# Four-phase transformer forward pass: attention, gated MLP, linear attention, routed experts

A Trainium2 kernel in raw Bass, and a series of changes to it. Each change is traced through the code, then its result is given.

The kernel runs 4096 tokens as eight groups of 512 through four phases, A to D, with one hand-written instruction stream per engine and counting semaphores between the streams. Phases B and D share one pipeline: for each chunk the tensor engine forms two products in PSUM banks, the scalar engine applies the activation, the vector engine multiplies the two, and a high part `hh` and a low part `hl` feed the down product. Both `hid` and its split parts have two slots that alternate by chunk, and `pre_ready`, `up_ready`, `act_done`, `hid_ready`, `hid_hi`, `hid_lo` and `down_done` count chunks. Between chunks, slot functions on the tensor, scalar and vector engines carry the normalisation of the next group (`front`) and the residual updates (`result_turn`, `update_stats`, `update`) through the `T0` banks. Those banks are handed over by `f_turned`, `f_hi`, `f_lo`, `u_turned` and `u_normed`.

## The inputs

The reference program's inputs, by name, type and shape:

~~~text
L0_attn_x: float32 [4, 1024, 256]
L0_attn_W: float32 [256, 768]
L0_attn_b: float32 [768]
L0_ffn_gate_W_packed: int32 [2048, 128]
L0_ffn_gate_scales: float32 [2048, 8]
L0_ffn_up_W_packed: int32 [2048, 128]
L0_ffn_up_scales: float32 [2048, 8]
L0_ffn_down_W_packed: int32 [256, 1024]
L0_ffn_down_scales: float32 [256, 64]
L1_attn_Wq: float32 [256, 256]
L1_attn_Wk: float32 [256, 256]
L1_attn_Wv: float32 [256, 256]
L1_attn_Wu: float32 [256, 256]
L1_attn_Wo: float32 [256, 256]
L1_ffn_gate_w: float32 [8, 256]
L1_ffn_gate_b: float32 [8]
L1_ffn_bias: float32 [8]
L1_ffn_w1: float32 [8, 176, 256]
L1_ffn_b1: float32 [8, 176]
L1_ffn_w2: float32 [8, 256, 176]
L1_ffn_b2: float32 [8, 256]
~~~

## The kernel

This version passes the check below. Parts that the changes do not touch are left out, as marked.

~~~python
from contextlib import ExitStack
import concourse.bass as bass
from concourse import mybir
ALU = mybir.AluOpType
ACT = mybir.ActivationFunctionType
AX_X = mybir.AxisListType.X
F32 = mybir.dt.float32
F32R = mybir.dt.float32r
I32 = mybir.dt.int32
U32 = mybir.dt.uint32
FP8 = mybir.dt.float8e4
P = 128
D = 256
KC = D // P
B = 4
TOK = 4 * 1024
NT = TOK // P
GT = 4
GW = GT * P
NG = NT // GT
ST = NT // B
MLP = 2048
FC = MLP // P
E, EH = 8, 176
MH = E * EH
MC = MH // P
HD = 16
NH = D // HD
EPS = 1e-5
CREDIT = 1
NEWTON = 3
E_BASE = 2.718281828459045
# ... lines 33 to 36 left out
DQ = FC
LEAD = {"B": 5, "D": 9}
def in_attention_update(g):
    return 0 if isinstance(g, int) and g == 0 else g * 2 - 1
def result_update(phase, g, last_g):
    if phase == "D":
        return g + UPDATE0["D"]
    return 2 * NG - 1 if last_g else g * 2 + 2
def build_program(nc, x_in, wqkv, bqkv, packed, scales, wl1, wo, w1, b1, w2, b2, gate_w, gate_b, gate_bias,
                  ident_in, mask_in, sel_in, out):
    with ExitStack() as ctx:
# ... lines 48 to 165 left out
        ps = ctx.enter_context(nc.psum_tensor("ps", [P, 8, GW], F32))
        def token_major(bank):
            return ps[:, bank:bank + 2, :].rearrange("p b (t c) -> p (b t) c", t=2)
        tok_banks = token_major(T0)
        names = ("w1_hi w1_lo w2_hi w2_lo sel_hi rt_hi rt_lo sel_raw u_neg "
                 "waited consts x_even x_odd wa_raw pk_in sc_in wc_raw wd_raw out_stored "
                 "half_ready wa_hi wa_lo "
                 "f_stats f_mv f_var f_rstd f_xn f_turned f_hi f_lo "
                 "u_turned u_stats u_mv u_var u_rstd u_nm u_normed u_added u_scaled "
                 "proj k_copied k_done v_done q_done "
                 "dq_f dq_code dq_scale dq_w dq_hi dq_lo "
                 "col_tot col_rn col_c0 col_c "
                 "pre_ready up_ready act_done hid_ready hid_hi hid_lo down_done "
                 "acc_copied "
                 "wc_hi wc_lo c_q c_kv c_u c_qhi c_qlo c_kvhi c_kvlo c_ucopied c_state c_masked c_sthi c_stlo "
                 "c_o c_ocopied c_hsum c_hrstd c_scaled c_gated o_turned o_hi o_lo "
                 "r_consts r_bias r_scores r_scored r_best r_found r_comb_hi r_chain r_gap r_second "
                 "r_comb r_turned r_copied "
                 ).split()
        S = {n: ctx.enter_context(nc.semaphore(n)) for n in names}
        x_loaded = (S["x_even"], S["x_odd"])
        block = ctx.enter_context(nc.Block())
        def apart(eng):
            eng.sem_inc(S["waited"], 1)
        def sequences(eng, first, last, body):
            with eng.Fori(first, last + 1) as b:
                body(b)
        def run_groups(eng, lead, chunks, begin, chunk, slot_work):
            begin()
            for c in range(lead):
                chunk(0, 0, c, 2)
                slot_work(0, 0, c, 2, None)
            def body(b, last_b=False):
                for half in range(2):
                    g = b * 2 + half
                    left = 1 - half if last_b else 2
                    for c in range(lead, chunks):
                        chunk(g, half, c, left)
                        slot_work(g, half, c, left, None)
# ... lines 205 to 211 left out
        def _(sp):
# ... lines 213 to 238 left out
            sp.dma_start(wcraw[:, :, 4 * D:5 * D], wo).then_inc(S["wc_raw"], 16)
            sp.wait_ge(S["down_done"], NG * FC)
            sp.dma_start(mask[:], mask_in).then_inc(S["consts"], 16)
            sp.dma_start(w1raw[:], w1).then_inc(S["wd_raw"], 16)
# ... lines 243 to 260 left out
        def _(pe):
# ... lines 262 to 269 left out
            def front(F, updates):
                if not (isinstance(updates, int) and updates == 0):
                    pe.wait_ge(S["u_normed"], updates)
                if not (isinstance(F, int) and F == 0):
                    pe.wait_ge(S["f_lo"], F * 2)
                pe.wait_ge(S["f_xn"], F + 1)
                for k in range(KC):
                    for t in range(GT):
                        last = pe.transpose(ps[:, T0 + k, t * P:(t + 1) * P], xn[:, t, k * P:(k + 1) * P], ident[:])
                last.then_inc(S["f_turned"], 1)
            def update_turn(updates, fronts):
                if not (isinstance(updates, int) and updates == 0):
                    pe.wait_ge(S["u_normed"], updates)
                pe.wait_ge(S["f_lo"], fronts * 2)
# ... lines 284 to 286 left out
                last.then_inc(S["u_turned"], 1)
            def front_ready(F):
                pe.wait_ge(S["f_hi"], F * 2 + 2)
                pe.wait_ge(S["f_lo"], F * 2 + 2)
# ... lines 291 to 294 left out
            def phase_a(b, last_b=False):
                for half in range(2):
                    g = b * 2 + half
                    front_ready(g)
                    order = ((2, 0, "k_done"), (4, 1, "v_done"), (3, 2, "k_done"), (5, 3, "v_done"),
                             (0, 4, "q_done"), (1, 5, "q_done"))
                    for n, (m, bank, reader) in enumerate(order):
                        if n in (0, 4):
                            if n == 0:
                                pe.wait_ge(S["k_done"], CREDIT + g * 2)
                                pe.wait_ge(S["v_done"], CREDIT + g * 2)
                            else:
                                pe.wait_ge(S["q_done"], CREDIT + g * 2)
                        cols = slice(m * P, (m + 1) * P)
                        product(ps[:, bank, :], [(wah[:, k, cols], wal[:, k, cols], xh[half][:, k, :], xl[half][:, k, :])
                                                 for k in range(KC)]).then_inc(S["proj"], 1)
                        if n == 3 and not (last_b and half == 1):
                            front(g + 1, 0)
            sequences(pe, 0, B - 2, phase_a)
            phase_a(B - 1, last_b=True)
            def hidden_layer(phase, chunks, pre, down, slot_work):
                n0 = 0 if phase == "B" else NG * FC
                def pre_chunk(half, c):
                    pre(half, c, (half * chunks + c) % 2 * 2)
                def chunk(g, half, c, left):
                    if c + 1 < chunks:
                        pre_chunk(half, c + 1)
                    elif left > 0:
                        front_ready(g + (FRONT0[phase] + 1))
                        if phase == "D":
                            pe.wait_ge(S["r_copied"], g + 2)
                        pre_chunk(1 - half, 0)
                    n = g * chunks + (c + n0)
                    pe.wait_ge(S["hid_hi"], n + 1)
                    pe.wait_ge(S["hid_lo"], n + 1)
                    if c == 0:
                        pe.wait_ge(S["acc_copied"], g * 2 + (0 if phase == "B" else 2 * NG))
                    down(half, c, (half * chunks + c) % 2).then_inc(S["down_done"], 1)
                def begin():
                    pre_chunk(0, 0)
                return begin, chunk, slot_work
            def result_turn(phase, g, last_g=False):
                pe.wait_ge(S["acc_copied"], g * 2 + (2 if phase == "B" else 2 * NG + 2))
                fronts = g + (FRONT0[phase] + (2 if phase == "B" else 3))
                update_turn(result_update(phase, g, last_g), FRONT0["D"] + NG if phase == "D" and last_g else fronts)
            def mlp_pre(half, c, bank):
                for m, dst, done in ((0, bank, "pre_ready"), (1, bank + 1, "up_ready")):
                    product(ps[:, dst, :], [(wfh[:, c, m, k, :], wfl[:, c, m, k, :], xh[half][:, k, :], xl[half][:, k, :])
                                            for k in range(KC)]).then_inc(S[done], 1)
            def mlp_down(half, c, slot):
                for m in range(KC):
                    step = c // 2 * 2 + m
                    last = product(ps[:, O0 + m, :], [(wfh[:, step, 2, c % 2, :], wfl[:, step, 2, c % 2, :],
                                                       hh[slot][:], hl[slot][:])], start=c == 0, stop=c == FC - 1)
                return last
            def attention_turn(g):
                pe.wait_ge(S["u_scaled"], g + 1)
                update_turn(in_attention_update(g), g + FRONT0["B"])
            def mlp_slot(g, half, c, left, prev):
                if c == 1 and prev is not None:
                    result_turn("B", prev)
                if c == 6 and left > 0:
                    attention_turn(g + 1)
                if c == 12:
                    front(g + (FRONT0["B"] + 1), g * 2 + 2 if left > 0 else 2 * NG - 1)
            attention_turn(0)
            front(FRONT0["B"], 1)
            front_ready(FRONT0["B"])
            pe.wait_ge(S["dq_hi"], DQ)
            pe.wait_ge(S["dq_lo"], CREDIT + DQ)
            run_groups(pe, LEAD["B"], FC, *hidden_layer("B", FC, mlp_pre, mlp_down, mlp_slot))
            def kv_u(g, half, t):
                tk = slice(t * P, (t + 1) * P)
                product(ps[:, 2 + t % 2, :], [(xh[half][:, k, tk], xl[half][:, k, tk], wch[:, k, D:3 * D],
                                               wcl[:, k, D:3 * D]) for k in range(KC)]).then_inc(S["c_kv"], 1)
                if t >= 2:
                    pe.wait_ge(S["c_ucopied"], g * GT + (t - 1))
                elif not (isinstance(g, int) and g == 0):
                    pe.wait_ge(S["c_qlo"], g * KC + (t + 1 - KC))
                product(ps[:, t % 2, 0:D], [(xh[half][:, k, tk], xl[half][:, k, tk], wch[:, k, 3 * D:4 * D],
                                             wcl[:, k, 3 * D:4 * D]) for k in range(KC)]).then_inc(S["c_u"], 1)
            def q_projection(g, half):
                for m in range(KC):
                    pe.wait_ge(S["c_ucopied"], g * GT + (m + 3))
                    cols = slice(m * P, (m + 1) * P)
                    product(ps[:, m, :], [(wch[:, k, cols], wcl[:, k, cols], xh[half][:, k, :], xl[half][:, k, :])
                                          for k in range(KC)]).then_inc(S["c_q"], 1)
            def accumulate(b, g, half, t):
                pe.wait_ge(S["c_kvlo"], g * GT + (t + 1))
                first, final = half == 0 and t == 0, half == 1 and t == GT - 1
                if first and not (isinstance(b, int) and b == 0):
                    pe.wait_ge(S["c_masked"], b)
                for m in range(KC):
# ... lines 388 to 393 left out
            def attend(b, pair):
                pe.wait_ge(S["c_stlo"], b + 1)
                if not (isinstance(b, int) and b == 0 and pair == 0):
                    pe.wait_ge(S["c_ocopied"], b * (ST // 2) + pair)
                for t in (pair * 2, pair * 2 + 1):
# ... lines 399 to 419 left out
            def step(b, g, half, seq=None, h=None):
                first = isinstance(g, int) and g == 0
                front_ready(g + FRONT0["C"])
                kv_u(g, half, 0)
                if first:
# ... lines 425 to 455 left out
            def phase_c(b):
                step(b, b * 2 + 1, 1, h=b * 2 - 2)
                step(b + 1, b * 2 + 2, 0, seq=b, h=b * 2 - 1)
            sequences(pe, 1, B - 2, phase_c)
            step(B - 1, NG - 1, 1, h=NG - 4)
            def router(F, half, bank=T0):
                front_ready(F)
                for t in range(GT):
                    tk = slice(t * P, (t + 1) * P)
                    last = product(ps[:, bank, t * E:(t + 1) * E], [(xh[half][:, k, tk], xl[half][:, k, tk],
                                                                     gwh[:, k, :], gwl[:, k, :]) for k in range(KC)])
                last.then_inc(S["r_scores"], 1)
            def router_turn(g, bank=T1):
                pe.wait_ge(S["r_comb"], g + 1)
                for t in range(GT):
                    last = pe.transpose(ps[0:2 * E, bank, t * P:(t + 1) * P], comb[:, t, :].bitcast(F32), ident[:])
                last.then_inc(S["r_turned"], 1)
# ... lines 473 to 488 left out
            pe.wait_ge(S["c_ocopied"], NT // 2)
            router_turn(0, O1)
            output_product(NG - 1)
            def expert_pre(half, c, bank):
                cols = slice(c * P, (c + 1) * P)
                product(ps[:, bank, :], [(w1h[:, k, cols], w1l[:, k, cols], xh[half][:, k, :], xl[half][:, k, :])
                                         for k in range(KC)]).then_inc(S["pre_ready"], 1)
                pe.matmul(ps[:, bank + 1, :], selr[:, cols], combT[half][:], start=True, stop=True) \
                    .then_inc(S["up_ready"], 1)
            def expert_down(half, c, slot):
                for m in range(KC):
                    cols = slice(m * P, (m + 1) * P)
                    if c == 0:
                        pe.matmul(ps[:, O0 + m, :], b2l[:, cols], combT[half][:], start=True, stop=False)
                        pe.matmul(ps[:, O0 + m, :], b2h[:, cols], combT[half][:], start=False, stop=False)
                    last = product(ps[:, O0 + m, :], [(w2h[:, c, cols], w2l[:, c, cols], hh[slot][:], hl[slot][:])],
                                   start=False, stop=c == MC - 1)
                return last
            def expert_slot(g, half, c, left, prev):
                if c == 0 and left > 0 and prev is not None:
                    front(g + (FRONT0["D"] + 1), g + (UPDATE0["D"] - 1))
                if c == 2 and left > 0:
                    if prev is None:
                        pe.wait_ge(S["u_normed"], UPDATE0["D"])
                    router(g + (FRONT0["D"] + 1), 1 - half)
                if c == 5 and left > 0:
                    router_turn(g + 1)
                if c == 6 and prev is not None:
                    if left > 0:
                        pe.wait_ge(S["r_copied"], g + 2)
                    result_turn("D", prev, left == 0)
            pe.wait_ge(S["u_normed"], UPDATE0["D"] - 1)
            pe.wait_ge(S["w1_hi"], 1)
            pe.wait_ge(S["w1_lo"], 1)
            pe.wait_ge(S["w2_hi"], 1)
            pe.wait_ge(S["w2_lo"], 1)
            pe.wait_ge(S["sel_hi"], 1)
            pe.wait_ge(S["r_copied"], 1)
            run_groups(pe, LEAD["D"], MC, *hidden_layer("D", MC, expert_pre, expert_down, expert_slot))
            result_turn("D", NG - 1, True)
        @block.scalar
        def _(act):
            def front(F, half):
                act.wait_ge(S["f_turned"], F + 1)
                for k in range(KC):
                    act.activation(xh[half][:, k, :], ps[:, T0 + k, :], ACT.Copy).then_inc(S["f_hi"], 1)
            def update(n, bank=T0):
                act.wait_ge(S["u_rstd"], n + 1)
                act.wait_ge(S["u_nm"], n + 1)
                act.wait_ge(S["u_added"], n)
                for t in range(GT):
                    last = act.activation(ry[:, t, :], token_major(bank)[:, t, :], ACT.Identity,
                                          bias=unm[:, t:t + 1], scale=urstd[:, t:t + 1])
                last.then_inc(S["u_normed"], 1)
# ... lines 543 to 567 left out
                    if not (last_b and half == 1):
                        front(g + 1, 1 - half)
                    for m in range(KC):
                        act.wait_ge(S["proj"], g * 6 + (5 + m))
                        act.activation(qT[:, m, bass.ds(g * GW, GW)], ps[:, 4 + m, :], ACT.Identity,
                                       bias=bq[:, m:m + 1])
                        act.activation(ps[:, 4 + m, :], ps[:, 4 + m, :], ACT.Square, bias=bq[:, m:m + 1],
                                       accum_out=colsum[:, bass.ds(g, 1), 2 + m]).then_inc(S["q_done"], 1)
                        if m == 0:
                            dequant_hi(1)
            sequences(act, 0, B - 2, phase_a)
            phase_a(B - 1, last_b=True)
            def copy_acc(g, phase, n):
                act.wait_ge(S["down_done"], g * FC + FC if phase == "B" else g * MC + (NG * FC + MC))
                act.wait_ge(S["u_turned"], n)
                for m in range(KC):
                    act.activation(rT[:, m, :], ps[:, O0 + m, :], ACT.Copy).then_inc(S["acc_copied"], 1)
            def hidden_layer(phase, chunks, func, bias, slot_work):
                n0 = 0 if phase == "B" else NG * FC
                def chunk(g, half, c, left):
                    n = g * chunks + (c + n0)
                    par = (half * chunks + c) % 2
                    act.wait_ge(S["pre_ready"], n + 1)
                    act.activation(hid[par][:], ps[:, par * 2, :], func, bias=bias(c)).then_inc(S["act_done"], 1)
                    act.wait_ge(S["hid_ready"], n + 1)
                    act.activation(hh[par][:], hid[par][:], ACT.Copy).then_inc(S["hid_hi"], 1)
                return (lambda: None), chunk, slot_work
            def mlp_slot(g, half, c, left, prev):
                if c == 0 and prev is not None:
                    copy_acc(prev, "B", prev * 2 + 2)
                if c == 4 and prev is not None:
                    update(prev * 2 + 2)
                if c == 9 and left > 0:
                    update(in_attention_update(g + 1))
                if c == 13:
                    front(g + (FRONT0["B"] + 1), 1 - half)
                if c == 14 and left == 0:
                    act.wait_ge(S["wc_raw"], 32)
                    act.activation(wch[:], wcraw[:, :, 0:4 * D], ACT.Copy).then_inc(S["wc_hi"], 1)
                    act.activation(woh[:], wcraw[:, :, 4 * D:5 * D], ACT.Copy).then_inc(S["wc_hi"], 1)
            update(0)
            front(FRONT0["B"], 0)
            act.preload_act_table(ACT.Gelu_apprx_tanh)
            run_groups(act, LEAD["B"], FC, *hidden_layer("B", FC, ACT.Gelu_apprx_tanh, lambda c: 0.0, mlp_slot))
            copy_acc(NG - 1, "B", 2 * NG - 1)
            act.preload_act_table(ACT.Silu)
            def kv_u(g, t):
                act.wait_ge(S["c_kv"], g * GT + (t + 1))
                act.activation(kvh[t % 2][:, 0:D], ps[:, 2 + t % 2, 0:D], ACT.Relu)
                act.activation(kvh[t % 2][:, D:2 * D], ps[:, 2 + t % 2, D:2 * D], ACT.Copy).then_inc(S["c_kvhi"], 1)
                act.wait_ge(S["c_u"], g * GT + (t + 1))
                act.activation(us[:, bass.ds(g * GT + t, 1), :].rearrange("p o c -> p (o c)"), ps[:, t % 2, 0:D],
                               ACT.Silu).then_inc(S["c_ucopied"], 1)
            def q_hi(g, half):
                for m in range(KC):
                    act.wait_ge(S["c_q"], g * KC + (m + 1))
                    act.activation(qh[:, m, half * GW:(half + 1) * GW], ps[:, m, :], ACT.Relu).then_inc(S["c_qhi"], 1)
            def output_hi(h, bank=T0):
                act.wait_ge(S["o_turned"], h + 1)
                for k in range(KC):
                    act.activation(oh[:, k, :], ps[:, bank + k, :], ACT.Copy).then_inc(S["o_hi"], 1)
            def attend(b, pair):
# ... lines 630 to 632 left out
                if pair >= 2:
                    act.wait_ge(S["c_hsum"], b * 2 + 1)
                elif not (isinstance(b, int) and b == 0):
                    act.wait_ge(S["c_hsum"], b * 2)
                act.activation(sq[:, pair % 2 * 2:pair % 2 * 2 + 2, :], o, ACT.Square).then_inc(S["c_ocopied"], 1)
            def step(g, half, seq=None, h=None):
                first = isinstance(g, int) and g == 0
                kv_u(g, 0)
                kv_u(g, 1)
# ... lines 642 to 650 left out
                if h is not None:
                    output_hi(h)
                kv_u(g, 3)
                if first:
                    front(FRONT0["C"] + 1, 1)
                if seq is not None:
                    attend(seq, 2)
                    attend(seq, 3)
                q_hi(g, half)
                if h is not None:
                    update(h + UPDATE0["C"])
            step(0, 0)
            step(1, 1)
            step(2, 0, seq=0)
            def phase_c(b):
                step(b * 2 + 1, 1, h=b * 2 - 2)
                step(b * 2 + 2, 0, seq=b, h=b * 2 - 1)
            sequences(act, 1, B - 2, phase_c)
            step(NG - 1, 1, h=NG - 4)
            def gates(g, half, bank=T1):
                act.wait_ge(S["r_turned"], g + 1)
                act.activation(combT[half][:], ps[0:2 * E, bank, :], ACT.Copy).then_inc(S["r_copied"], 1)
            def expert_slot(g, half, c, left, prev):
                if c == 0 and prev is not None:
                    copy_acc(prev, "D", prev + UPDATE0["D"])
                if c == 1 and left > 0 and prev is not None:
                    front(g + (FRONT0["D"] + 1), 1 - half)
                if c == 6 and left > 0:
                    gates(g + 1, 1 - half)
                if c == 8 and prev is not None:
                    update(prev + UPDATE0["D"])
            act.wait_ge(S["wd_raw"], 112)
            for hi, raw in ((gwh, gw), (b2h, b2s)):
                act.activation(hi[:], raw[:], ACT.Copy).then_inc(S["rt_hi"], 1)
            attend(B - 1, 0)
            attend(B - 1, 1)
            output_hi(NG - 3, G0)
            attend(B - 1, 2)
            attend(B - 1, 3)
            act.activation(w1h[:], w1raw[:], ACT.Copy).then_inc(S["w1_hi"], 1)
            update(NG - 3 + UPDATE0["C"], G0)
            front(FRONT0["D"] + 1, 1)
            output_hi(NG - 2, G1)
            act.wait_ge(S["c_gated"], NG - 2)
            act.activation(w2h[:], w2raw[:], ACT.Copy).then_inc(S["w2_hi"], 1)
            output_hi(NG - 1)
            gates(0, 0, O1)
            update(NG - 2 + UPDATE0["C"], G1)
            act.wait_ge(S["sel_raw"], 16)
            act.activation(selr[:], sel[:], ACT.Copy).then_inc(S["sel_hi"], 1)
            update(NG - 1 + UPDATE0["C"])
# ... lines 702 to 705 left out
        def _(dve):
# ... lines 707 to 709 left out
            dve.sem_inc(S["o_lo"], CREDIT)
            def front_stats(F, g, updates):
                dve.wait_ge(S["u_added"], updates)
                apart(dve)
                for t in range(GT):
                    last = dve.bn_stats(fstats[:, t, :], x[:, bass.ds(g * GT + t, 1), :].rearrange("p o c -> p (o c)"))
                last.then_inc(S["f_stats"], 1)
                dve.wait_ge(S["f_stats"], F + 1)
                apart(dve)
                for t in range(GT):
                    last = dve.bn_aggr(fmv[:, t, :], fstats[:, t, :])
                last.then_inc(S["f_mv"], 1)
            def front_norm(F, g):
                dve.wait_ge(S["f_rstd"], F + 1)
                dve.wait_ge(S["f_turned"], F)
                for t in range(GT):
                    last = dve.tensor_scalar(xn[:, t, :], x[:, bass.ds(g * GT + t, 1), :].rearrange("p o c -> p (o c)"),
                                             fmv[:, t, 0:1], frstd[:, t:t + 1], ALU.subtract, ALU.mult)
                last.then_inc(S["f_xn"], 1)
            def front_lo(F, half):
                for k in range(KC):
                    dve.wait_ge(S["f_hi"], F * 2 + (k + 1))
                    dve.tensor_tensor(xl[half][:, k, :], ps[:, T0 + k, :], xh[half][:, k, :].bitcast(F32),
                                      ALU.subtract).then_inc(S["f_lo"], 1)
            def update_stats(n, bank=T0):
                dve.wait_ge(S["u_turned"], n + 1)
                apart(dve)
                for t in range(GT):
                    last = dve.bn_stats(ustats[:, t, :], token_major(bank)[:, t, :])
                last.then_inc(S["u_stats"], 1)
                dve.wait_ge(S["u_stats"], n + 1)
                if not (isinstance(n, int) and n == 0):
                    dve.wait_ge(S["u_nm"], n)
                apart(dve)
                for t in range(GT):
                    last = dve.bn_aggr(umv[:, t, :], ustats[:, t, :])
                last.then_inc(S["u_mv"], 1)
            dve.wait_ge(S["x_even"], 16)
            front_stats(0, 0, 0)
            front_norm(0, 0)
            dve.wait_ge(S["wa_hi"], 1)
            dve.tensor_tensor(wal[:], waraw[:], wah[:].bitcast(F32), ALU.subtract).then_inc(S["wa_lo"], 1)
            dve.wait_ge(S["consts"], 48)
            front_lo(0, 0)
            def phase_a(b, last_b=False):
                for half in range(2):
                    g = b * 2 + half
                    def codes(s):
                        step = g * 2 + s
                        f0 = step * 6
                        dve.wait_ge(S["sc_in"], step * 16 + 16)
                        dve.tensor_scalar(sc[:], sc[:], FP8_UNIT, None, ALU.mult).then_inc(S["dq_scale"], 1)
                        dve.wait_ge(S["pk_in"], step * 16 + 16)
                        dve.wait_ge(S["dq_w"], CREDIT + step)
                        dve.tensor_scalar(code[:], pk[:], 0x07, 2, ALU.bitwise_and, ALU.logical_shift_left) \
                            .then_inc(S["dq_f"], 1)
                        for n, (bitmask, shift) in enumerate(((0x08, 4), (0x70, 6), (0x80, 8))):
                            dve.wait_ge(S["dq_f"], f0 + (2 * n + 1))
# ... lines 768 to 773 left out
                    if front_next:
                        gn = g + 1
                        dve.wait_ge(x_loaded[1 - half], (b + half) * 16 + 16)
                        front_stats(gn, gn, 0)
                    codes(0)
                    dve.wait_ge(S["proj"], g * 6 + 2)
# ... lines 780 to 808 left out
            def scale(g, n):
                dve.wait_ge(S["u_turned"], n)
                for m in range(KC):
                    last = dve.tensor_scalar(rT[:, m, :], qT[:, m, bass.ds(g * GW, GW)],
                                             colc[:, bass.ds(g, 1), m], None, ALU.mult)
                last.then_inc(S["u_scaled"], 1)
            def hidden_layer(phase, chunks, slot_work):
                n0 = 0 if phase == "B" else NG * FC
                def chunk(g, half, c, left):
                    n = g * chunks + (c + n0)
                    par = (half * chunks + c) % 2
                    dve.wait_ge(S["act_done"], n + 1)
                    dve.wait_ge(S["up_ready"], n + 1)
                    dve.tensor_tensor(hid[par][:], hid[par][:], ps[:, par * 2 + 1, :], ALU.mult) \
                        .then_inc(S["hid_ready"], 1)
                    dve.wait_ge(S["hid_hi"], n + 1)
                    dve.tensor_tensor(hl[par][:], hid[par][:], hh[par][:].bitcast(F32), ALU.subtract) \
                        .then_inc(S["hid_lo"], 1)
                return (lambda: None), chunk, slot_work
            def mlp_slot(g, half, c, left, prev):
                if c == 3 and prev is not None:
                    update_stats(prev * 2 + 2)
                if left > 0:
                    n = g * 2 + 1
                    if c == 5:
                        scale(g + 1, n)
                    if c == 7:
                        update_stats(n)
                if c == 10:
                    if left > 0:
                        front_stats(g + (FRONT0["B"] + 1), g + 1, g * 2 + 2)
                    else:
                        front_stats(FRONT0["C"], 0, 2 * NG - 1)
                if c == 11:
                    front_norm(g + (FRONT0["B"] + 1), g + 1 if left > 0 else 0)
                if c == 13:
                    front_lo(g + (FRONT0["B"] + 1), 1 - half)
                    if left == 0:
                        front_stats(FRONT0["C"] + 1, 1, 2 * NG - 1)
                if c == 14 and left == 0:
                    front_norm(FRONT0["C"] + 1, 1)
                if c == 15 and left == 0:
                    dve.wait_ge(S["wc_hi"], 2)
                    dve.tensor_tensor(wcl[:], wcraw[:, :, 0:4 * D], wch[:].bitcast(F32), ALU.subtract) \
                        .then_inc(S["wc_lo"], 1)
                    dve.tensor_tensor(wol[:], wcraw[:, :, 4 * D:5 * D], woh[:].bitcast(F32), ALU.subtract) \
                        .then_inc(S["wc_lo"], 1)
            scale(0, 0)
            update_stats(0)
            front_stats(FRONT0["B"], 0, 1)
            front_norm(FRONT0["B"], 0)
            front_lo(FRONT0["B"], 0)
            run_groups(dve, LEAD["B"], FC, *hidden_layer("B", FC, mlp_slot))
            def kv_lo(g, t):
                dve.wait_ge(S["c_kvhi"], g * GT + (t + 1))
                dve.scalar_tensor_tensor(kvl[t % 2][:, 0:D], ps[:, 2 + t % 2, 0:D], 0.0,
                                         kvh[t % 2][:, 0:D].bitcast(F32), ALU.max, ALU.subtract)
                dve.tensor_tensor(kvl[t % 2][:, D:2 * D], ps[:, 2 + t % 2, D:2 * D],
                                  kvh[t % 2][:, D:2 * D].bitcast(F32), ALU.subtract).then_inc(S["c_kvlo"], 1)
            def q_lo(g, half):
                for m in range(KC):
                    dve.wait_ge(S["c_qhi"], g * KC + (m + 1))
                    dve.scalar_tensor_tensor(ql[:, m, half * GW:(half + 1) * GW], ps[:, m, :], 0.0,
                                             qh[:, m, half * GW:(half + 1) * GW].bitcast(F32), ALU.max, ALU.subtract) \
                        .then_inc(S["c_qlo"], 1)
            def gate(h, half):
                heads = obuf[:, half * GT:(half + 1) * GT, :].rearrange("p t (h d) -> p (t h) d", d=HD)
                rstd = hrstd[:, half * GT * NH:(half + 1) * GT * NH].unsqueeze(2).to_broadcast([P, GT * NH, HD])
                dve.tensor_tensor(heads, heads, rstd, ALU.mult).then_inc(S["c_scaled"], 1)
            def output_lo(h, bank=T0):
                for k in range(KC):
                    dve.wait_ge(S["o_hi"], h * 2 + (k + 1))
                    dve.tensor_tensor(ol[:, k, :], ps[:, bank + k, :], oh[:, k, :].bitcast(F32), ALU.subtract) \
                        .then_inc(S["o_lo"], 1)
# ... lines 883 to 900 left out
                def link(ins):
                    k[0] += 1
                    ins.then_inc(S["c_hrstd"], 1)
                    dve.wait_ge(S["c_hrstd"], b * links + k[0])
# ... lines 905 to 914 left out
            def step(g, half, seq=None, h=None):
                first = isinstance(g, int) and g == 0
                F = g + (FRONT0["C"] + 1)
                gx = 0 if isinstance(g, int) and g == NG - 1 else g + 1
                if not first:
                    front_stats(F, gx, UPDATE0["C"] + 1 if isinstance(g, int) and g == NG - 1 else UPDATE0["C"])
                if seq is not None and half == 0:
                    mask_state(seq)
# ... lines 923 to 951 left out
            def phase_c(b):
                step(b * 2 + 1, 1, seq=b - 1, h=b * 2 - 2)
                step(b * 2 + 2, 0, seq=b, h=b * 2 - 1)
            sequences(dve, 1, B - 2, phase_c)
            step(NG - 1, 1, seq=B - 2, h=NG - 4)
            RC = 9
            def linker(g, k):
                def link(ins):
                    k[0] += 1
                    ins.then_inc(S["r_chain"], 1)
                    dve.wait_ge(S["r_chain"], g * RC + k[0])
                return link
            def pick(g, bank=T0):
                link = linker(g, [0])
                dve.wait_ge(S["r_scores"], g + 1)
                dve.tensor_tensor(score[:], ps[:, bank, 0:GT * E].rearrange("p (t e) -> p t e", e=E),
                                  gbs[:].unsqueeze(1).to_broadcast([P, GT, E]), ALU.add).then_inc(S["r_scored"], 1)
                dve.wait_ge(S["r_scored"], g + 1)
                apart(dve)
                for t in range(GT):
                    last = dve.max(best[:, t, :], score[:, t, :])
                last.then_inc(S["r_best"], 1)
                dve.wait_ge(S["r_best"], g + 1)
                apart(dve)
                for t in range(GT):
                    last = dve.max_index(besti[:, t, :], best[:, t, :], score[:, t, :])
                last.then_inc(S["r_found"], 1)
                dve.tensor_tensor(gap[:], best[:, :, 1], best[:, :, 0], ALU.subtract).then_inc(S["r_gap"], 1)
                dve.wait_ge(S["r_found"], g + 1)
                link(dve.tensor_copy(bestf[:], besti[:]))
                rows = iota[:].unsqueeze(1).to_broadcast([P, GT, E])
                link(dve.tensor_tensor(pick1[:], rows, bestf[:, :, 0:1].to_broadcast([P, GT, E]), ALU.is_equal))
                link(dve.tensor_tensor(pick2[:], rows, bestf[:, :, 1:2].to_broadcast([P, GT, E]), ALU.is_equal))
            def combine(g):
                k = [3]
                link = linker(g, k)
                dve.wait_ge(S["r_second"], g + 1)
                link(dve.tensor_scalar(denom[:], second[:], 1.0, None, ALU.add))
                link(dve.reciprocal(gate1[:], denom[:]))
                link(dve.tensor_tensor(gate2[:], gate1[:], second[:], ALU.mult))
                link(dve.tensor_tensor(pick1[:], pick1[:], gate1[:].unsqueeze(2).to_broadcast([P, GT, E]), ALU.mult))
                link(dve.tensor_tensor(pick2[:], pick2[:], gate2[:].unsqueeze(2).to_broadcast([P, GT, E]), ALU.mult))
                link(dve.tensor_tensor(pick1[:], pick1[:], pick2[:], ALU.add))
                assert k[0] == RC
                dve.tensor_copy(comb[:, :, 0:E], pick1[:]).then_inc(S["r_comb_hi"], 1)
                dve.wait_ge(S["r_comb_hi"], g + 1)
                dve.tensor_tensor(comb[:, :, E:2 * E], pick1[:], comb[:, :, 0:E].bitcast(F32), ALU.subtract) \
                    .then_inc(S["r_comb"], 1)
# ... lines 1000 to 1003 left out
            mask_state(B - 1)
            gate(NG - 3, 1)
            front_stats(FRONT0["D"] + 1, 1, UPDATE0["C"] + 2)
            output_lo(NG - 3, G0)
            head_sums(B - 1, 0)
            front_norm(FRONT0["D"] + 1, 1)
            update_stats(NG - 3 + UPDATE0["C"], G0)
            head_sums(B - 1, 1)
            head_rstd(B - 1)
            gate(NG - 2, 0)
            gate(NG - 1, 1)
            dve.wait_ge(S["r_bias"], 1)
            dve.wait_ge(S["r_consts"], E + 1)
            pick(0, O0)
            front_lo(FRONT0["D"] + 1, 1)
            combine(0)
            output_lo(NG - 2, G1)
            dve.wait_ge(S["w1_hi"], 1)
            dve.tensor_tensor(w1l[:], w1raw[:], w1h[:].bitcast(F32), ALU.subtract).then_inc(S["w1_lo"], 1)
            update_stats(NG - 2 + UPDATE0["C"], G1)
            dve.wait_ge(S["w2_hi"], 1)
            dve.tensor_tensor(w2l[:], w2raw[:], w2h[:].bitcast(F32), ALU.subtract).then_inc(S["w2_lo"], 1)
            output_lo(NG - 1)
            update_stats(NG - 1 + UPDATE0["C"])
            def expert_slot(g, half, c, left, prev):
                if c == 1 and left > 0 and prev is not None:
                    front_lo(g + (FRONT0["D"] + 1), 1 - half)
                if c == 3 and left > 0:
                    pick(g + 1)
                if c == 4 and left > 0:
                    combine(g + 1)
                if c == 7 and prev is not None:
                    update_stats(prev + UPDATE0["D"])
                if c == 9 and left > 1:
                    front_stats(g + (FRONT0["D"] + 2), g + 2, g + (UPDATE0["C"] + 3))
                if c == 10 and left > 1:
                    front_norm(g + (FRONT0["D"] + 2), g + 2)
            run_groups(dve, LEAD["D"], MC, *hidden_layer("D", MC, expert_slot))
            update_stats(NG - 1 + UPDATE0["D"])
        @block.gpsimd
        def _(pool):
            pool.sem_inc(S["dq_w"], CREDIT)
            pool.sem_inc(S["dq_lo"], CREDIT)
            pool.wait_ge(S["half_ready"], 1)
            def front(F):
                pool.wait_ge(S["f_mv"], F + 1)
                pool.wait_ge(S["f_xn"], F)
                apart(pool)
                pool.tensor_scalar(fvar[:], fmv[:, :, 1], EPS, None, ALU.add).then_inc(S["f_var"], 1)
                pool.wait_ge(S["f_var"], F + 1)
                pool.tensor_tensor(frstd[:], fvar[:], neghalf[:, 0:GT], ALU.pow).then_inc(S["f_rstd"], 1)
            def update(n, g):
                pool.wait_ge(S["u_mv"], n + 1)
                apart(pool)
                pool.tensor_scalar(uvar[:], umv[:, :, 1], EPS, None, ALU.add).then_inc(S["u_var"], 1)
                pool.tensor_scalar(unm[:], umv[:, :, 0], -1.0, None, ALU.mult).then_inc(S["u_neg"], 1)
                pool.wait_ge(S["u_var"], n + 1)
                pool.tensor_tensor(urstd[:], uvar[:], neghalf[:, 0:GT], ALU.pow).then_inc(S["u_rstd"], 1)
                pool.wait_ge(S["u_neg"], n + 1)
                pool.wait_ge(S["u_rstd"], n + 1)
                pool.tensor_tensor(unm[:], unm[:], urstd[:], ALU.mult).then_inc(S["u_nm"], 1)
                pool.wait_ge(S["u_normed"], n + 1)
                apart(pool)
                xg = x[:, bass.ds(g * GT, GT), :]
                pool.tensor_tensor(xg, xg, ry[:], ALU.add).then_inc(S["u_added"], 1)
# ... lines 1069 to 1117 left out
            def step(g, h, half):
                front(g + (FRONT0["C"] + 1))
                gate(h, half)
                update(h + UPDATE0["C"], h)
            front(FRONT0["C"] + 2)
            front(FRONT0["C"] + 3)
            def phase_c(b):
                step(b * 2 + 1, b * 2 - 2, 0)
                step(b * 2 + 2, b * 2 - 1, 1)
            sequences(pool, 1, B - 2, phase_c)
            step(NG - 1, NG - 4, 0)
            def second_gate(g):
                pool.wait_ge(S["r_gap"], g + 1)
                pool.tensor_tensor(second[:], ebase[:], gap[:], ALU.pow).then_inc(S["r_second"], 1)
# ... lines 1132 to 1150 left out
def kernel(L0_attn_x, L0_attn_W, L0_attn_b, L0_ffn_gate_W_packed, L0_ffn_gate_scales, L0_ffn_up_W_packed,
# ... lines 1152 to 1157 left out
    def in_rows(w):
        return a(w).reshape(P, KC, -1)
    def pack_in(w, t):
        return a(w).reshape(FC // 2, P, 2, t).transpose(0, 2, 3, 1).reshape(FC, t, P)
    def pack_down(w, t):
        return a(w).reshape(P, KC, FC // 2, t).transpose(2, 1, 3, 0).reshape(FC, t, P)
# ... lines 1164 to 1167 left out
    arrays = {
# ... lines 1169 to 1184 left out
        "sel_in": np.tile(np.repeat(np.eye(E), EH, axis=1), (2, 1)).astype(np.float32),
# ... lines 1186 to 1188 left out
    args = [nc.dram_tensor(n, v.shape, mybir.dt.from_np(v.dtype), kind="ExternalInput").ap() for n, v in arrays.items()]
    out = nc.dram_tensor("out", (NT, P, D), F32, kind="ExternalOutput").ap()
# ... lines 1191 to 1195 left out
~~~

## The check

Each version is built for the chip and then run in the instruction-level simulator with its race detector on. The run must end, and the outputs must be finite and agree with the reference within bounds. A version can fail by a data race (a PSUM bank conflict among them), a semaphore race, a deadlock, NaN or inf, wrong values, a read of memory that it has not written, or a refusal by the build. The simulator fills memory that was never written with NaN and refuses most reads of bytes that still belong to an earlier tile.

## Change 1, to the kernel above

~~~diff
--- before.py
+++ after.py
@@ -353,9 +353,9 @@
             def mlp_slot(g, half, c, left, prev):
                 if c == 1 and prev is not None:
                     result_turn("B", prev)
-                if c == 6 and left > 0:
+                if c == 5 and left > 0:
                     attention_turn(g + 1)
-                if c == 12:
+                if c == 10:
                     front(g + (FRONT0["B"] + 1), g * 2 + 2 if left > 0 else 2 * NG - 1)
             attention_turn(0)
             front(FRONT0["B"], 1)
~~~

In the tensor engine's mlp_slot, the change moves attention_turn from c == 6 to c == 5 and front from c == 12 to c == 10. Two things are to be checked: whether the vector engine can reach front_norm at c == 11 and raise f_xn while the tensor engine waits in front, and whether attention_turn writes the T0 banks only after the preceding update has finished reading them.

The tensor engine's chunk 10 runs `pre_chunk(half, c + 1)` before its `down`, so the products of chunk 11 are issued before `front` waits on `f_xn`. The vector engine's chunk 11 needs `up_ready` from these, and `act_done` and `hid_hi` from the scalar engine's chunk 11. It then enters `front_norm`, whose `f_turned` wait names only earlier fronts and whose `f_rstd` follows `front_stats` at c == 10. In every group but the last, the front's `u_normed` count of 2g + 2 comes from update 2g + 1: turned at slot 5, measured at 7, applied by the scalar engine at 9. In the last group the count of `2 * NG - 1` comes from the update that the scalar engine applies at slot 4. Nothing there waits for a later tensor instruction.

`attention_turn(g + 1)` passes 2g + 1 to `pe.wait_ge(S["u_normed"], updates)`. The preceding update is number 2g. The scalar engine's last `T0` read for it, at slot 4, raises `u_normed` to 2g + 1, and that read follows the vector engine's `bn_stats` reads through `u_stats`, `u_mv` and `u_rstd`. For g = 0, `update(0)` gives the single count. `u_scaled` comes from `scale(g + 1, n)` at vector slot 5, and chunk 5's products were issued in chunk 4.

Verdict: it passes the check.

Result: the version passed the check.

## Change 2, to the kernel above

~~~diff
--- before.py
+++ after.py
@@ -317,14 +317,16 @@
                 def pre_chunk(half, c):
                     pre(half, c, (half * chunks + c) % 2 * 2)
                 def chunk(g, half, c, left):
-                    if c + 1 < chunks:
-                        pre_chunk(half, c + 1)
+                    n = g * chunks + (c + n0)
+                    pe.wait_ge(S["hid_ready"], n + 1)
+                    if c + 2 < chunks:
+                        pre_chunk(half, c + 2)
                     elif left > 0:
-                        front_ready(g + (FRONT0[phase] + 1))
-                        if phase == "D":
-                            pe.wait_ge(S["r_copied"], g + 2)
-                        pre_chunk(1 - half, 0)
-                    n = g * chunks + (c + n0)
+                        if c + 2 == chunks:
+                            front_ready(g + (FRONT0[phase] + 1))
+                            if phase == "D":
+                                pe.wait_ge(S["r_copied"], g + 2)
+                        pre_chunk(1 - half, c + 2 - chunks)
                     pe.wait_ge(S["hid_hi"], n + 1)
                     pe.wait_ge(S["hid_lo"], n + 1)
                     if c == 0:
@@ -332,6 +334,7 @@
                     down(half, c, (half * chunks + c) % 2).then_inc(S["down_done"], 1)
                 def begin():
                     pre_chunk(0, 0)
+                    pre_chunk(0, 1)
                 return begin, chunk, slot_work
             def result_turn(phase, g, last_g=False):
                 pe.wait_ge(S["acc_copied"], g * 2 + (2 if phase == "B" else 2 * NG + 2))
@@ -353,9 +356,9 @@
             def mlp_slot(g, half, c, left, prev):
                 if c == 1 and prev is not None:
                     result_turn("B", prev)
-                if c == 6 and left > 0:
+                if c == 5 and left > 0:
                     attention_turn(g + 1)
-                if c == 12:
+                if c == 10:
                     front(g + (FRONT0["B"] + 1), g * 2 + 2 if left > 0 else 2 * NG - 1)
             attention_turn(0)
             front(FRONT0["B"], 1)
@@ -511,9 +514,9 @@
                     if prev is None:
                         pe.wait_ge(S["u_normed"], UPDATE0["D"])
                     router(g + (FRONT0["D"] + 1), 1 - half)
-                if c == 5 and left > 0:
+                if c == 4 and left > 0:
                     router_turn(g + 1)
-                if c == 6 and prev is not None:
+                if c == 5 and prev is not None:
                     if left > 0:
                         pe.wait_ge(S["r_copied"], g + 2)
                     result_turn("D", prev, left == 0)
@@ -597,9 +600,9 @@
                     copy_acc(prev, "B", prev * 2 + 2)
                 if c == 4 and prev is not None:
                     update(prev * 2 + 2)
-                if c == 9 and left > 0:
+                if c == 8 and left > 0:
                     update(in_attention_update(g + 1))
-                if c == 13:
+                if c == 12:
                     front(g + (FRONT0["B"] + 1), 1 - half)
                 if c == 14 and left == 0:
                     act.wait_ge(S["wc_raw"], 32)
@@ -673,7 +676,7 @@
             def expert_slot(g, half, c, left, prev):
                 if c == 0 and prev is not None:
                     copy_acc(prev, "D", prev + UPDATE0["D"])
-                if c == 1 and left > 0 and prev is not None:
+                if c == 2 and left > 0 and prev is not None:
                     front(g + (FRONT0["D"] + 1), 1 - half)
                 if c == 6 and left > 0:
                     gates(g + 1, 1 - half)
~~~

The change issues pre_chunk two chunks ahead behind a hid_ready wait, and moves several tensor- and scalar-engine slots, including the scalar front in expert_slot to c == 2. Two things are to be checked: whether each write of hh and hl follows the down product that last read that slot, and whether front_lo at c == 1 can receive f_hi without the scalar engine first needing a later hid_ready.

Chunk n uses slot n % 2 of `hh` and `hl`. `begin` issues the products of chunks 0 and 1. Tensor chunk 0 then issues chunk 2's products by `pre_chunk(half, c + 2)`, and only afterwards its own `down`, which reads `hh[0]` and `hl[0]`. Scalar chunk 2 waits for `pre_ready` and `hid_ready` at 3, then overwrites `hh[0]`. The third `hid_ready` rests on the third `up_ready`, which chunk 2's products raise. The Trainium skill's TensorE page has matmuls complete in program order, so that count covers nothing behind those products, and `down` of chunk 0 stands behind them. No `down_done` wait guards the write: a data race on `hh[0]` in phase B's first group. `hl[0]` is equally open.

In `expert_slot` the scalar `front` now follows scalar chunk 2, which waits for that chunk's `hid_ready`. The vector engine raises it after slot 1, where `front_lo` waits for `f_hi` of the same front. This circle is a second fault, a deadlock in phase D, and phase B runs first.

Verdict: it fails with a data race.

Result: the version failed with a data race.

~~~text
RaceCondition: Single-core race (core 0)
WRITE(hh0_109) without proper synchronization with prior op READ(hh0_109) which is PE instruction #410, but this WRITE is only synchronized with PE instructions through #404.
Prior Instruction I-654 :  PE Matmult out=[dt.float32@ps_set+2560:[[4096, 128], [1, 512]]] in=[dt.float32r@hh0_109_set:[[512, 128], [1, 512]], dt.float32r@wfl_114_set+1280:[[12288, 128], [1, 128]]] start_tensor_calc=False stop_tensor_calc=False tile_size=(128, 128) tile_position=(0, 0)  update:S[down_done]++1
Current Instruction I-4620 : ACT Activation wait:S[hid_ready]>=3 out=[dt.float32r@hh0_109_set:[[512, 128], [1, 512]]] in=[dt.float32@hid0_107_set:[[512, 128], [1, 512]], 0, 1, 0] func=ActivationFunctionType.Copy  update:S[hid_hi]++1
~~~

## Change 3, to the kernel above

~~~diff
--- before.py
+++ after.py
@@ -590,6 +590,8 @@
                     act.wait_ge(S["pre_ready"], n + 1)
                     act.activation(hid[par][:], ps[:, par * 2, :], func, bias=bias(c)).then_inc(S["act_done"], 1)
                     act.wait_ge(S["hid_ready"], n + 1)
+                    if not (isinstance(n, int) and n < 2):
+                        act.wait_ge(S["down_done"], n - 1)
                     act.activation(hh[par][:], hid[par][:], ACT.Copy).then_inc(S["hid_hi"], 1)
                 return (lambda: None), chunk, slot_work
             def mlp_slot(g, half, c, left, prev):
~~~

The change makes the scalar engine wait for down_done to reach n - 1 before writing hh[par], except where n is a Python integer below 2. Two things are to be checked: whether n - 1 counts exactly through the product that last read hh[par] in both phases, and whether the tensor engine can always issue that product without needing the hid_hi increment that the new wait precedes.

Each tensor chunk ends in `.then_inc(S["down_done"], 1)`, so chunk n - 2 brings the count to n - 1. The slot is `(half * chunks + c) % 2`. With `FC` = 16, `MC` = 11, g = 2b + half and n0 = 0 or 128, it equals n % 2 in both phases, so the last reader of `hh[par]` is chunk n - 2. Phase B numbers its chunks 0 to 127 and phase D 128 to 215 without a gap; chunk 128 waits for 127, the count that chunk 126 completes. Only n = 0 and n = 1 skip the wait, and no product has read their slots.

The `down` of chunk n - 2 waits for `hid_hi` and `hid_lo` at n - 1, which the scalar and vector engines raise in their own chunk n - 2. When the scalar engine reaches the new wait it has passed `hid_ready` at n + 1, which needs `up_ready` at n + 1. The tensor engine issues those products behind `down` of chunk n - 2, and by the Trainium skill's TensorE page matmuls complete in program order. The count is already there, so no circle can form.

Verdict: it passes the check.

Result: the version passed the check.

## Change 4, on top of change 1

~~~diff
--- before.py
+++ after.py
@@ -332,6 +332,7 @@
                     down(half, c, (half * chunks + c) % 2).then_inc(S["down_done"], 1)
                 def begin():
                     pre_chunk(0, 0)
+                    pre_chunk(0, 1)
                 return begin, chunk, slot_work
             def result_turn(phase, g, last_g=False):
                 pe.wait_ge(S["acc_copied"], g * 2 + (2 if phase == "B" else 2 * NG + 2))
@@ -511,9 +512,9 @@
                     if prev is None:
                         pe.wait_ge(S["u_normed"], UPDATE0["D"])
                     router(g + (FRONT0["D"] + 1), 1 - half)
-                if c == 5 and left > 0:
+                if c == 4 and left > 0:
                     router_turn(g + 1)
-                if c == 6 and prev is not None:
+                if c == 5 and prev is not None:
                     if left > 0:
                         pe.wait_ge(S["r_copied"], g + 2)
                     result_turn("D", prev, left == 0)
@@ -590,6 +591,8 @@
                     act.wait_ge(S["pre_ready"], n + 1)
                     act.activation(hid[par][:], ps[:, par * 2, :], func, bias=bias(c)).then_inc(S["act_done"], 1)
                     act.wait_ge(S["hid_ready"], n + 1)
+                    if not (isinstance(n, int) and n < 2):
+                        act.wait_ge(S["down_done"], n - 1)
                     act.activation(hh[par][:], hid[par][:], ACT.Copy).then_inc(S["hid_hi"], 1)
                 return (lambda: None), chunk, slot_work
             def mlp_slot(g, half, c, left, prev):
@@ -597,9 +600,9 @@
                     copy_acc(prev, "B", prev * 2 + 2)
                 if c == 4 and prev is not None:
                     update(prev * 2 + 2)
-                if c == 9 and left > 0:
+                if c == 8 and left > 0:
                     update(in_attention_update(g + 1))
-                if c == 13:
+                if c == 12:
                     front(g + (FRONT0["B"] + 1), 1 - half)
                 if c == 14 and left == 0:
                     act.wait_ge(S["wc_raw"], 32)
@@ -673,7 +676,7 @@
             def expert_slot(g, half, c, left, prev):
                 if c == 0 and prev is not None:
                     copy_acc(prev, "D", prev + UPDATE0["D"])
-                if c == 1 and left > 0 and prev is not None:
+                if c == 2 and left > 0 and prev is not None:
                     front(g + (FRONT0["D"] + 1), 1 - half)
                 if c == 6 and left > 0:
                     gates(g + 1, 1 - half)
@@ -834,17 +837,17 @@
                         scale(g + 1, n)
                     if c == 7:
                         update_stats(n)
-                if c == 10:
+                if c == 9:
                     if left > 0:
                         front_stats(g + (FRONT0["B"] + 1), g + 1, g * 2 + 2)
                     else:
                         front_stats(FRONT0["C"], 0, 2 * NG - 1)
-                if c == 11:
+                if c == 10:
                     front_norm(g + (FRONT0["B"] + 1), g + 1 if left > 0 else 0)
-                if c == 13:
+                if c == 12:
                     front_lo(g + (FRONT0["B"] + 1), 1 - half)
-                    if left == 0:
-                        front_stats(FRONT0["C"] + 1, 1, 2 * NG - 1)
+                if c == 13 and left == 0:
+                    front_stats(FRONT0["C"] + 1, 1, 2 * NG - 1)
                 if c == 14 and left == 0:
                     front_norm(FRONT0["C"] + 1, 1)
                 if c == 15 and left == 0:
@@ -1026,11 +1029,11 @@
             output_lo(NG - 1)
             update_stats(NG - 1 + UPDATE0["C"])
             def expert_slot(g, half, c, left, prev):
-                if c == 1 and left > 0 and prev is not None:
+                if c == 2 and left > 0 and prev is not None:
                     front_lo(g + (FRONT0["D"] + 1), 1 - half)
-                if c == 3 and left > 0:
+                if c == 4 and left > 0:
                     pick(g + 1)
-                if c == 4 and left > 0:
+                if c == 5 and left > 0:
                     combine(g + 1)
                 if c == 7 and prev is not None:
                     update_stats(prev + UPDATE0["D"])
~~~

The change adds pre_chunk(0, 1) to begin, adds a down_done wait before the hh write, and shifts slots on three engines. Two things are to be checked: whether router_turn at c == 4 can receive r_comb from combine at c == 5 without a circular wait, and whether each pre_ready and up_ready count still stands for the chunk that its waiter reads from ps.

`router_turn(g + 1)` waits at slot 4 for `r_comb` at g + 2, which `combine(g + 1)` raises at vector slot 5. The vector engine needs chunk 5 to get there, and tensor chunk 4 issues `pre_chunk(half, c + 1)`, chunk 5's products, before its slot. Scalar chunk 5's new wait names the `down` of chunk 3, issued earlier still, and `pick` uses scores from tensor slot 2. That place has no circle.

`begin` now raises `pre_ready` to 2, the second count being chunk 1 in bank 2. `chunk` still opens with `pre_chunk(half, c + 1)`, so tensor chunk 0 issues chunk 1's products again, into banks 2 and 3, before its first wait. Scalar chunk 1 waits for `pre_ready` at 2, which `begin` met, and reads `ps[:, par * 2, :]`, bank 2. Nothing orders that read against the repeated write over all 128 partitions. The Trainium skill's PSUM page makes two engines on one bank and quadrant at once a collision on the chip, reads included. Every later count in phase B is one short too: chunk 2's wait for 3 is met by the repeat of chunk 1.

Verdict: it fails with a data race.

Result: the version failed with a data race.

~~~text
PsumBankConflict: PSUM bank conflict (core 0): Activation READ(ps) and the earlier PE WRITE(ps) both use PSUM bank 2, partitions 0-31, and nothing orders them: the earlier instruction is PE instruction #398 and engine Activation is only synchronized with PE instructions through #386. Two engines may not access one 2048-byte PSUM bank within the same 32-partition quadrant at the same time, reads included and whether or not their bytes overlap (here partitions 0-127 on PE and 0-127 on Activation): the bank is one single-ported RAM per partition and the hardware does not arbitrate. On trn2 the NEFF runs to completion and NRT reports TRAINIUM_NC_ERROR_TYPE_PSUM_COLLISION (NRT_EXEC_COMPLETED_WITH_ERR, code 1004), a colliding read can return corrupted data and a colliding Activation or DVE write is mostly dropped; measured for every pairing of a PE write, an Activation read or write and a DVE read or write in one block, clean across quadrants and across banks. Order the two with a semaphore wait, or put them on different banks. (neuron-cc's scheduler fences such pairs, in a pass concourse does not run; Tile serializes the accesses to each PSUM bank.)
[cut]
~~~
